# A change to a kernel

A Trainium2 kernel in raw Bass. Each change is traced through the code before it is run; then its result is given, and at the end why.

## The inputs

From the reference program:

~~~python
kernel_name = 'mk_adaln_d1_jaxref_r8_7c9596'
~~~

The reference program's inputs, by name, type and shape:

~~~text
L0_attn_x: float32 [4, 1024, 128]
L0_attn_W_q: float32 [128, 128]
L0_attn_W_k: float32 [128, 128]
L0_attn_W_v: float32 [128, 128]
L0_attn_W_o: float32 [128, 128]
L0_attn_gn_weight: float32 [128]
L0_attn_gn_bias: float32 [128]
L0_ffn_router_w: float32 [8, 128]
L0_ffn_router_b: float32 [8]
L0_ffn_w1: float32 [8, 512, 128]
L0_ffn_b1: float32 [8, 512]
L0_ffn_w2: float32 [8, 128, 512]
L0_ffn_b2: float32 [8, 128]
L0_ffn_ln_w: float32 [128]
L0_ffn_ln_b: float32 [128]
L0_c: float32 [4, 128]
L0_wmod: float32 [128, 768]
~~~

## The kernel

This version passes the check below. Parts that the changes do not touch are left out, as marked.

~~~python
from contextlib import ExitStack
import numpy as np
import concourse.bass as bass
from concourse import mybir
F32 = mybir.dt.float32
I32 = mybir.dt.int32
ACT = mybir.ActivationFunctionType
ALU = mybir.AluOpType
AX = mybir.AxisListType
P = 128
HEADS = 16
DH = P // HEADS
BATCHES = 4
SEQ = 1024
TILES = BATCHES * SEQ // P
TPB = SEQ // P
C = 64
CPT = P // C
GROUPS = 4
HPG = HEADS // GROUPS
HALF = HEADS // 2
POOL_HEADS = 10
LANE = 64 + DH
EXPERTS = 8
FF = 512
FC = FF // P
TOKENS = TILES * P
TOP_K = 2
SLOTS = 256
NS = SLOTS // P
REGION = TOKENS + SLOTS
NOWHERE = 8 * TOKENS
ROW = P + 2
WIDE = 4
RING = 4
STEPS = TOP_K * TOKENS // SLOTS + EXPERTS - 1
ROUNDS = -(-STEPS // RING)
LAST_ROUND = STEPS - RING * (ROUNDS - 1)
EPS = 1e-5
EPS_FFN = 1e-12
STAGES = 16
AB_STEPS = TILES + STAGES
PEELED = 2
def shape_constants():
    gamma = 1.0 - 2.0 ** (-5.0 - np.arange(HEADS, dtype=np.float64))
    head = np.arange(P) // DH
    j, i = np.arange(C)[:, None], np.arange(C)[None, :]
    decay = np.where(i >= j, gamma[:, None, None] ** np.maximum(i - j, 0), 0.0) / np.sqrt(DH)
    decay = np.tile(decay.transpose(1, 0, 2).reshape(C, HEADS * C), (CPT, 1))
    qdec = np.tile(gamma[head][:, None] ** (i + 1) / np.sqrt(DH), (1, CPT))
    chunk = np.arange(TILES * CPT)
    tables = {
# ... lines 53 to 57 left out
        "kdec": np.tile(gamma[head][None, :] ** (C - 1 - j), (CPT, 1)),
# ... lines 59 to 62 left out
        "region": np.tile(REGION * np.arange(EXPERTS)[None, :], (P, 1)),
        "token": np.arange(P)[:, None] + P * np.arange(TILES)[None, :],
        "rank": np.tile(np.arange(EXPERTS, 0, -1.0)[None, :], (P, 1)),
# ... lines 66 to 68 left out
def plan_tables():
    e = np.arange(EXPERTS)
    tables = {
        "fill": np.tile(SLOTS * np.arange(TOKENS // SLOTS), EXPERTS),
        "upto": (e[None, :] <= e[:, None]).ravel(),
        "step": np.repeat(np.arange(STEPS), EXPERTS),
        "index": np.arange(STEPS),
        "start": REGION * e,
    }
    return {k: np.ascontiguousarray(v, np.float32) for k, v in tables.items()}
WEIGHTS = [("wqT", P), ("wkT", P), ("wvT", P), ("wkT2", P), ("woT", P), ("wmod", 6 * P), ("cT", BATCHES),
           ("gn_w", 1), ("gn_b", 1), ("rwT", EXPERTS), ("r_b", EXPERTS), ("ln_w", P), ("ln_b", P)]
EXPERT_COLS = FF + FC * P + FC + P
def offsets(widths):
    at, out = 0, {}
    for name, n in widths:
        out[name] = (at, at + n)
        at += n
    return out, at
def build(nc, x, weights, consts, experts, plan, out):
# ... lines 89 to 91 left out
    dispatch = nc.dram_tensor("dispatch", (EXPERTS * REGION + SLOTS, ROW), F32).ap()
    returned = nc.dram_tensor("returned", (TOP_K * TOKENS, P), F32).ap()
    with ExitStack() as ctx:
        def sb(name, cols, parts=P, dtype=F32):
            return ctx.enter_context(nc.sbuf_tensor(name, [parts, cols], dtype))
        def sem(name):
            return ctx.enter_context(nc.semaphore(name))
        CONST = sb("CONST", const_cols)
        WGT = sb("WGT", weight_cols)
        def const(name):
            return CONST[:, const_at[name][0]:const_at[name][1]]
        def wgt(name):
            return WGT[:, weight_at[name][0]:weight_at[name][1]]
        X = sb("X", TILES * P)
        YT = sb("YT", TILES * P)
        ROWS = [sb(f"ROWS_{k}", TILES * ROW) for k in range(TOP_K)]
# ... lines 108 to 118 left out
        MOD = sb("MOD", BATCHES * 4 * P)
        gate = sb("gate", 2 * BATCHES * P)
        WOG = sb("WOG", BATCHES * P)
        LNW, LNB = sb("LNW", BATCHES * P), sb("LNB", BATCHES * P)
# ... lines 123 to 125 left out
        hT = [sb(f"hT_{p}", P) for p in range(2)]
        QK = [sb(f"QK_{p}", 2 * P) for p in range(2)]
        Qm = [sb(f"Qm_{p}", HEADS * P) for p in range(2)]
        Qd = [sb(f"Qd_{p}", P) for p in range(2)]
        V = [sb(f"V_{p}", GROUPS * HPG * LANE) for p in range(2)]
        Kd = [sb(f"Kd_{p}", P) for p in range(2)]
        PR = [sb(f"PR_{p}", HEADS * C) for p in range(2)]
        UM = sb("UM", CPT * P)
        STATE = [sb(f"STATE_{n}", GROUPS * 64) for n in range(2 * CPT)]
        yn = [sb(f"yn_{g}", WIDE * P) for g in range(2)]
        hn = [sb(f"hn_{g}", WIDE * P) for g in range(2)]
        h2 = [sb(f"h2_{g}", WIDE * P) for g in range(2)]
        h2t = [sb(f"h2t_{g}", WIDE * P) for g in range(2)]
        BE = TPB * EXPERTS
        route = sb("route", 4 * BE)
        CHOSEN = [sb(f"CHOSEN_{n}", 2 * BE) for n in range(4)]
        CHOSEN_BEFORE = sb("CHOSEN_BEFORE", EXPERTS)
        topv = sb("topv", 4 * TPB)
        slotf = sb("slotf", TOP_K * TPB)
        SLOT = sb("SLOT", TOP_K * TILES, dtype=I32)
        PLAN = sb("PLAN", plan_cols, 1)
        plan_w = sb("plan_w", 4 * EXPERTS + 2 * STEPS * EXPERTS + 4 * STEPS + EXPERTS * (TOKENS // SLOTS), 1)
        STEP_START = sb("STEP_START", STEPS, 1, I32)
        STEP_EXPERT = sb("STEP_EXPERT", STEPS, 1, I32)
        FILLED = sb("FILLED", EXPERTS, 1, I32)
        PADDING = sb("PADDING", NS * ROW)
        IN = [sb(f"IN_{r}", NS * ROW) for r in range(RING)]
        EW = [sb(f"EW_{r}", EXPERT_COLS) for r in range(RING)]
        DEST = [sb(f"DEST_{p}", NS, dtype=I32) for p in range(2)]
        INT = [sb(f"INT_{p}", SLOTS) for p in range(2)]
        HID = [sb(f"HID_{f}", SLOTS) for f in range(FC)]
        RES = [sb(f"RES_{p}", SLOTS) for p in range(2)]
        tick = sb("tick", 2)
        BACK = [buffer[:, 0:TOP_K * WIDE * P] for buffer in PR + V]
        fin = [Qm[g // 4][:, g % 4 * WIDE * P:(g % 4 + 1) * WIDE * P] for g in range(TILES // WIDE)]
        fstat = sb("fstat", TILES * 6)
        bank = [ctx.enter_context(nc.psum_tensor(f"bank{n}", [P, 512], F32)) for n in range(8)]
        BB, QB, KB, YB = bank[0], bank[1], bank[2], bank[3]
        TB, GM = QB[:, 2 * P:3 * P], QB[:, 3 * P:3 * P + 2]
        SC = bank[4:8]
        x_loaded = [sem(f"x_loaded{b}") for b in range(BATCHES)]
        decay_loaded, gm_read = sem("decay_loaded"), sem("gm_read")
        const_loaded, wgt_loaded = sem("const_loaded"), sem("wgt_loaded")
        dve_chain, act_step, pool_step, silu_ready = sem("dve_chain"), sem("act_step"), sem("pool_step"), sem("silu_ready")
        tick_done = sem("tick_done")
        var_ready, rstd_ready = sem("var_ready"), sem("rstd_ready")
        mod_ready, mod_read = sem("mod_ready"), sem("mod_read")
        h0_ready, h0T_ready, hT_ready = sem("h0_ready"), sem("h0T_ready"), sem("hT_ready")
        qk_ps, qk_ready, kv_ready, qm_ready = sem("qk_ps"), sem("qk_ready"), sem("kv_ready"), sem("qm_ready")
        qm2_ready = sem("qm2_ready")
        kvs_ready, qd_ready = sem("kvs_ready"), sem("qd_ready")
        sc_ready, p_ready = sem("sc_ready"), sem("p_ready")
        u_ready, um_ready, s_ready = sem("u_ready"), sem("um_ready"), sem("s_ready")
        y_ready, YT_ready = sem("y_ready"), sem("YT_ready")
        ystat_ready = sem("ystat_ready")
        gmean_ready, gm_ready, gn_ready = sem("gmean_ready"), sem("gm_ready"), sem("gn_ready")
        yn_ready, att_ready, x2_ready = sem("yn_ready"), sem("att_ready"), sem("x2_ready")
        n2_ready, m2_ready, h2_ready = sem("n2_ready"), sem("m2_ready"), sem("h2_ready")
        h2T_ready, h2t_ready, lg_ready, lg_read = sem("h2T_ready"), sem("h2t_ready"), sem("lg_ready"), sem("lg_read")
        row_ready, exp_in, exp_out = sem("row_ready"), sem("exp_in"), sem("exp_out")
        chosen_ready, rank_ready, rank_read = sem("chosen_ready"), sem("rank_ready"), sem("rank_read")
        slot_ready, scattered, padded = sem("slot_ready"), sem("scattered"), sem("padded")
        plan_loaded, count_ready, plan_ready = sem("plan_loaded"), sem("count_ready"), sem("plan_ready")
        in_loaded = [sem(f"in_loaded{r}") for r in range(RING)]
        ew_loaded = [sem(f"ew_loaded{r}") for r in range(RING)]
        inT_ps, inT_ready, dest_ready = sem("inT_ps"), sem("inT_ready"), sem("dest_ready")
        hid_ps, hid_ready, moe_ready, res_ready = sem("hid_ps"), sem("hid_ready"), sem("moe_ready"), sem("res_ready")
        sum_ready = sem("sum_ready")
        sent_back = [sem(f"sent_back{p}") for p in range(2)]
        back_loaded = [sem(f"back_loaded{r}") for r in range(4)]
        total_ready = sem("total_ready")
        shift2_ready = sem("shift2_ready")
        sum_ps, shift_ready = sem("sum_ps"), sem("shift_ready")
        fin_a, fin_b, fin_ready, fin_late = sem("fin_a"), sem("fin_b"), sem("fin_ready"), sem("fin_late")
        stored = sem("stored")
        BY_POOL = TILES // WIDE - 2
        block = ctx.enter_context(nc.Block())
        def need(eng, s, value):
            if isinstance(value, int) and value <= 0:
                return
            eng.wait_ge(s, value)
        def phases_a_b(eng, step, stage, early=None):
            def peeled(t, n):
                step(t, t % 2)
                if early:
                    early(n)
            for t in range(PEELED):
                peeled(t, t)
            with eng.Fori(PEELED // 2, (TPB - PEELED) // 2) as pair:
# ... lines 215 to 223 left out
        def stages(stage, t):
            if isinstance(t, int):
                for b in sorted(range(BATCHES), reverse=(t >= TILES)):
                    if 0 <= t - TPB * (b + 1) < STAGES:
                        stage(b, t - TPB * (b + 1))
        def expert_loop(eng, step):
            for r in range(RING):
                step(r, r)
            with eng.Fori(1, ROUNDS - 1) as turn:
                for r in range(RING):
                    step(RING * turn + r, r)
            for r in range(LAST_ROUND):
                step(RING * (ROUNDS - 1) + r, r)
        def cols(tensor, t, n=P):
            return tensor[:, t * n:(t + 1) * n] if isinstance(t, int) else tensor[:, bass.ds(t * n, n)]
        def last_tile(t):
            return isinstance(t, int) and t == TILES - 1
        def near_end(t):
            return isinstance(t, int) and t >= TILES - 2
        @block.sync
        def _(sp):
# ... lines 245 to 254 left out
            def load_weights(i, r):
                need(sp, res_ready, i - RING + 1)
                e = sp.value_load(cols(STEP_EXPERT, i, 1), min_val=0, max_val=EXPERTS - 1)
                sp.dma_start(EW[r][:, :], experts[bass.ds(e, 1)].rearrange("a p n -> p (a n)")).then_inc(ew_loaded[r], 16)
            def load_rows(i, r):
                start = sp.value_load(cols(STEP_START, i, 1), min_val=0, max_val=EXPERTS * REGION)
                if isinstance(i, int) and i == 0:
                    sp.wait_ge(padded, 16 * (EXPERTS + 1))
                    sp.wait_ge(scattered, 16 * TOP_K * TILES)
                sp.dma_start(IN[r][:, :].rearrange("p (n d) -> p n d", d=ROW),
                             dispatch[bass.ds(start, SLOTS), :].rearrange("(n p) d -> p n d", p=P))\
                  .then_inc(in_loaded[r], 16)
            def load_step(i, r):
                if not (isinstance(i, int) and i < RING):
                    load_weights(i, r)
                load_rows(i, r)
            sp.wait_ge(plan_ready, 3)
            for r in range(RING):
                load_weights(r, r)
            expert_loop(sp, load_step)
            for p in range(2):
                sp.wait_ge(sent_back[p], 16 * NS * ((STEPS + 1 - p) // 2))
            back_v = returned.rearrange("(k g n p) d -> g p k n d", k=TOP_K, n=WIDE, p=P)
            out_v = out.rearrange("b (g n p) d -> (b g) p n d", n=WIDE, p=P)
            def load_back(g):
                need(sp, sum_ps, g - 3)
                dst = BACK[g % 4].rearrange("p (k n d) -> p k n d", k=TOP_K, d=P)
                for k in range(TOP_K):
                    sp.dma_start(dst[:, k], back_v[g][:, k]).then_inc(back_loaded[g % 4], 16)
            def store(g):
                if g < BY_POOL:
                    sp.wait_ge(fin_ready, g + 1)
                else:
                    sp.wait_ge(fin_late, g + 1 - BY_POOL)
                sp.dma_start(out_v[g], fin[g].rearrange("p (n d) -> p n d", d=P)).then_inc(stored, 16)
# ... lines 290 to 295 left out
        def _(pool):
# ... lines 297 to 310 left out
            def rsqrt(dst, src):
                step[0] += 1
                pool.wait_ge(var_ready, step[0])
                n = dst.shape[1]
                nc.gpsimd.tensor_tensor(dst, src, minus_half[:, 0:n], ALU.pow).then_inc(rstd_ready, 1)
            def rsqrt_tiles(dst, b):
                at = slice(b * TPB, (b + 1) * TPB)
                rsqrt(dst[:, at], var[:, at])
            rsqrt_tiles(rstd1, 0)
            def queries(u, p):
                need(pool, qk_ready, u + 1)
                need(pool, sc_ready, 2 * (u - 1))
                nc.gpsimd.tensor_tensor(Qm[p][:, 0:POOL_HEADS * P].rearrange("p (h i) -> p h i", i=P),
                                        QK[p][:, 0:P].unsqueeze(1).broadcast_to((P, POOL_HEADS, P)),
                                        const("of_head")[:, 0:POOL_HEADS].unsqueeze(2)
                                        .broadcast_to((P, POOL_HEADS, P)), ALU.mult).then_inc(qm_ready, 1)
                need(pool, y_ready, u - 1)
                first = isinstance(u, int) and u % TPB == 0
                nc.gpsimd.tensor_tensor(Qd[p][:, :], QK[p][:, 0:P], const("qdec_first" if first else "qdec"),
                                        ALU.mult).then_inc(qd_ready, 1)
            def a_step(t, p):
                if not last_tile(t):
                    queries(t + 1, 1 - p)
            def early(n):
                if n + 1 < BATCHES:
                    rsqrt_tiles(rstd1, n + 1)
# ... lines 337 to 358 left out
            def send_back(i, r):
                p = r % 2
                need(pool, tick_done, i)
                need(pool, res_ready, i + 1)
                nc.gpsimd.tensor_tensor(tick[:, 0:1], tick[:, 1:2], tick[:, 1:2], ALU.add).then_inc(tick_done, 1)
                for n in range(NS):
                    nc.gpsimd.indirect_dma_start(
                        returned, bass.IndirectOffsetOnAxis(DEST[p][:, n:n + 1], 0),
                        RES[p][:, n * P:(n + 1) * P], None,
                        bounds_check=TOP_K * TOKENS - 1, oob_is_err=False).then_inc(sent_back[p], 16)
            expert_loop(pool, send_back)
            def add_residual(g):
                pool.wait_ge(fin_b, g + 1)
                nc.gpsimd.tensor_tensor(fin[g], fin[g], YT[:, g * WIDE * P:(g + 1) * WIDE * P], ALU.add)\
                    .then_inc(fin_ready, 1)
# ... lines 374 to 379 left out
        def _(act):
            act.wait_ge(wgt_loaded, 16)
            nc.scalar.activation(silu[:, 0:BATCHES], wgt("cT"), ACT.Exp, scale=-1.0).then_inc(act_step, 1)
            def front(u, p):
                need(act, h0T_ready, u + 1)
                need(act, kv_ready, u - 1)
                nc.scalar.activation(hT[p][:, :], TB[:, 0:P], ACT.Identity, bias=cols(shiftT, u, 1),
                                     scale=cols(scaleT, u, 1)).then_inc(hT_ready, 1)
            def queries_keys(u, p):
                need(act, qk_ps, u + 1)
                need(act, sc_ready, 2 * (u - 1))
                need(act, qd_ready, u - 1)
                nc.scalar.activation(QK[p][:, :], QB[:, 0:2 * P], ACT.Copy).then_inc(qk_ready, 1)
                need(act, qk_ready, u + 1)
                for h in range(POOL_HEADS, HEADS):
                    last = nc.scalar.activation(Qm[p][:, h * P:(h + 1) * P], QK[p][:, 0:P], ACT.Copy,
                                                scale=const("of_head")[:, h:h + 1])
                last.then_inc(qm2_ready, 1)
            def y_back(t):
                need(act, y_ready, t + 1)
                for g in range(GROUPS):
                    for c in range(CPT):
                        src = YB[64 * (g % 2) + 32 * c:64 * (g % 2) + 32 * (c + 1), g // 2 * C:(g // 2 + 1) * C]
                        dst = cols(YT[32 * g:32 * (g + 1), :], 2 * t + c, C)
                        last = nc.scalar.activation(dst, src, ACT.Copy)
                last.then_inc(YT_ready, 1)
            def step(t, p):
                stages(b_first, t)
                if not last_tile(t):
                    queries_keys(t + 1, 1 - p)
                stages(b_stage, t)
                if not near_end(t):
                    front(t + 2, p)
                stages(b_last, t)
                y_back(t)
            def norm_y(g, b):
                act.wait_ge(gn_ready, b + 1)
                need(act, att_ready, g - 1)
                for n in range(WIDE):
                    last = nc.scalar.activation(yn[g % 2][:, n * P:(n + 1) * P], cols(YT, g * WIDE + n), ACT.Identity,
                                                bias=gsc[:, 4 * b:4 * b + 1], scale=gsc[:, 4 * b + 3:4 * b + 4])
                last.then_inc(yn_ready, 1)
            def normalise_x2(b, p):
                act.wait_ge(shift2_ready, b + 1)
                need(act, h2_ready, 2 * (b - 1) + p + 1)
                for n in range(WIDE):
                    t = b * TPB + p * WIDE + n
                    last = nc.scalar.activation(hn[p][:, n * P:(n + 1) * P], cols(X, t), ACT.Identity,
                                                bias=cols(mean2, t, 1), scale=cols(rstd2, t, 1))
                last.then_inc(n2_ready, 1)
            def h2_back(g, p):
                act.wait_ge(h2T_ready, g + 1)
                need(act, lg_ready, g // 2)
                nc.scalar.activation(h2t[p][:, :], BB[:, :], ACT.Copy).then_inc(h2t_ready, 1)
            def row_copies(g, p):
                for k in range(TOP_K):
                    dst = ROWS[k][:, g * WIDE * ROW:(g + 1) * WIDE * ROW].rearrange("p (n d) -> p n d", d=ROW)
                    nc.scalar.activation(dst[:, :, 0:P], h2[p][:, :].rearrange("p (n d) -> p n d", d=P), ACT.Copy)\
                        .then_inc(row_ready, 1)
            def b_first(b, s):
                if s in (8, 9):
                    h2_back(2 * b + s - 8, s - 8)
                if s == 11:
                    act.wait_ge(exp_in, b + 1)
                    nc.scalar.activation(topv[:, 3 * TPB:4 * TPB], topv[:, 2 * TPB:3 * TPB], ACT.Exp)\
                        .then_inc(exp_out, 1)
            def b_stage(b, s):
                if s in (3, 4):
                    norm_y(2 * b + s - 3, b)
                if s in (6, 7):
                    normalise_x2(b, s - 6)
                if s in (8, 9):
                    row_copies(2 * b + s - 8, s - 8)
            def b_last(b, s):
                if s == 1:
                    act.wait_ge(gm_ready, b + 1)
                    nc.scalar.activation(gsc[:, 4 * b:4 * b + 2], GM, ACT.Copy).then_inc(gm_read, 1)
            act.wait_ge(const_loaded, 16)
            act.wait_ge(mod_read, 2)
            front(0, 0)
            queries_keys(0, 0)
            front(1, 1)
            phases_a_b(act, step, None)
            for t in range(TILES, AB_STEPS):
                stages(b_first, t)
                stages(b_stage, t)
                stages(b_last, t)
            padding = PADDING[:, :].rearrange("p (n d) -> p n d", d=ROW)
            act.wait_ge(plan_ready, 1)
            for e in range(EXPERTS):
                end = act.value_load(FILLED[0:1, e:e + 1], min_val=e * REGION, max_val=e * REGION + TOKENS)
                act.dma_start(dispatch[bass.ds(end, SLOTS), :].rearrange("(n p) d -> p n d", p=P), padding)\
                   .then_inc(padded, 16)
            act.dma_start(dispatch[EXPERTS * REGION:, :].rearrange("(n p) d -> p n d", p=P), padding)\
               .then_inc(padded, 16)
            def gelu(i, r):
                for f in range(FC):
                    need(act, hid_ps, i * FC + f + 1)
                    if f == 0:
                        need(act, moe_ready, i)
                    nc.scalar.activation(HID[f][:, :], bank[f][:, 0:SLOTS], ACT.Gelu,
                                         bias=EW[r][:, FF + FC * P + f:FF + FC * P + f + 1]).then_inc(hid_ready, 1)
            expert_loop(act, gelu)
            for b in range(BATCHES):
                act.wait_ge(shift_ready, b + 1)
                for g in (2 * b, 2 * b + 1):
                    for n in range(WIDE):
                        t = g * WIDE + n
                        last = nc.scalar.activation(fin[g][:, n * P:(n + 1) * P], bank[g][:, n * P:(n + 1) * P],
                                                    ACT.Identity, bias=cols(mean1, t, 1), scale=cols(rstd1, t, 1))
                    last.then_inc(fin_a, 1)
        @block.tensor
        def _(pe):
            mm = nc.tensor.matmul
            pe.wait_ge(wgt_loaded, 16)
            pe.wait_ge(silu_ready, 1)
            for n in range(2):
                mm(BB[:, n * BATCHES:(n + 1) * BATCHES], wgt("wmod")[:, n * P:(n + 1) * P],
                   silu[:, 2 * BATCHES:3 * BATCHES], start=True, stop=True, skip_group_check=True)\
                    .then_inc(mod_ready, 1)
            for b in range(BATCHES):
                mm(SC[b][:, :], cols(silu_bc, b), wgt("wmod")[:, 2 * P:6 * P],
                   start=True, stop=True).then_inc(mod_ready, 1)
            def transpose_in(u, p):
                need(pe, h0_ready, u + 1)
                need(pe, hT_ready, u)
                need(pe, qk_ready, u)
                nc.tensor.transpose(TB, h0[p][:, :], const("ident")).then_inc(h0T_ready, 1)
            def project_qk(u, p):
                need(pe, hT_ready, u + 1)
                need(pe, qk_ready, u)
                if isinstance(u, int):
                    need(pe, gm_read, (u - 3) // TPB)
                mm(QB[:, 0:P], wgt("wqT"), hT[p][:, :], start=True, stop=True)
                mm(QB[:, P:2 * P], wgt("wkT"), hT[p][:, :], start=True, stop=True, skip_group_check=True)\
                    .then_inc(qk_ps, 1)
            def project_kv(u, p):
                need(pe, kvs_ready, u)
                need(pe, um_ready, u)
                mm(KB[:, 0:2 * P], hT[p][:, :], WGT[:, weight_at["wvT"][0]:weight_at["wkT2"][1]],
                   start=True, stop=True, skip_group_check=True).then_inc(kv_ready, 1)
            def scores(t, p):
                need(pe, qm_ready, t + 1)
                q = Qm[p][:, :].rearrange("p (h i) -> p h i", i=P)
                for s in range(2):
                    if s == 1:
                        need(pe, qm2_ready, t + 1)
                    need(pe, p_ready, 2 * (t - 2) + s + 1)
                    for c in range(CPT):
                        at = slice(c * C, (c + 1) * C)
                        last = mm(SC[2 * p + s][at, :], QK[p][:, P + c * C:P + (c + 1) * C],
                                  q[:, s * HALF:(s + 1) * HALF, at], start=True, stop=True)
                    last.then_inc(sc_ready, 1)
            def state_update(t, p):
                need(pe, kvs_ready, t + 1)
                need(pe, um_ready, t)
                values = V[p][:, :].rearrange("p (h c) -> p h c", c=LANE)
                for c in range(CPT):
                    last = mm(KB[:, (2 + c) * P:(3 + c) * P], Kd[p][:, :], values[:, :, 32 * c:32 * c + DH],
                              start=True, stop=True, skip_group_check=True)
                last.then_inc(u_ready, 1)
            def outputs(t, p):
                need(pe, YT_ready, t)
                need(pe, qd_ready, t + 1)
                need(pe, s_ready, 2 * t + 1)
                out_at = lambda g: (slice(64 * (g % 2), 64 * (g % 2 + 1)), slice(g // 2 * C, (g // 2 + 1) * C))
                for s in range(2):
                    for c in range(CPT):
                        for g in (2 * s, 2 * s + 1):
                            rows, at = out_at(g)
                            mm(YB[rows, at], STATE[2 * p + c][:, 64 * g:64 * (g + 1)], Qd[p][:, c * C:(c + 1) * C],
                               start=(c == 0), stop=False, skip_group_check=True)
                    need(pe, p_ready, 2 * t + s + 1)
                    for a in range(HPG):
                        for g in (2 * s, 2 * s + 1):
                            rows, at = out_at(g)
                            col, h = g * HPG * LANE + 64 * a, g * HPG + a
                            last = mm(YB[rows, at], V[p][:, col:col + 64], PR[p][:, h * C:(h + 1) * C],
                                      start=False, stop=(a == HPG - 1), skip_group_check=True)
                last.then_inc(y_ready, 1)
            def step(t, p):
                if not last_tile(t):
                    project_qk(t + 1, 1 - p)
                state_update(t, p)
                scores(t, p)
                if not last_tile(t):
                    project_kv(t + 1, 1 - p)
                stages(b_first, t)
                if not near_end(t):
                    transpose_in(t + 2, p)
                stages(b_stage, t)
                outputs(t, p)
            def attend(b, p):
                g = 2 * b + p
                pe.wait_ge(yn_ready, g + 1)
                if p == 0:
                    need(pe, rank_read, b)
                else:
                    pe.wait_ge(x2_ready, g)
                for n in range(WIDE):
                    last = mm(BB[:, n * P:(n + 1) * P], yn[p][:, n * P:(n + 1) * P], cols(WOG, b), start=True,
                              stop=True, skip_group_check=True)
                last.then_inc(att_ready, 1)
            def h2_transpose(b, p):
                g = 2 * b + p
                pe.wait_ge(h2_ready, g + 1)
                if p == 0:
                    pe.wait_ge(x2_ready, g + 2)
                else:
                    pe.wait_ge(h2t_ready, g)
                for n in range(WIDE):
                    at = slice(n * P, (n + 1) * P)
                    last = nc.tensor.transpose(BB[:, at], h2[p][:, at], const("ident"))
                last.then_inc(h2T_ready, 1)
            def b_first(b, s):
                if s == 1:
                    pe.wait_ge(gmean_ready, b + 1)
                    pe.wait_ge(qk_ready, min(TPB * (b + 1) + 3, TILES))
                    mm(GM, const("head_mean"), gn[:, 2 * b:2 * b + 2], start=True, stop=True, skip_group_check=True)\
                        .then_inc(gm_ready, 1)
            def b_stage(b, s):
# ... lines 601 to 604 left out
                if s == 9:
                    pe.wait_ge(h2t_ready, 2 * b + 2)
                    for t in range(TPB):
                        at = t % WIDE * P
                        last = mm(BB[:, t * EXPERTS:(t + 1) * EXPERTS], h2t[t // WIDE][:, at:at + P], wgt("rwT"),
                                  start=True, stop=True, skip_group_check=True)
                    last.then_inc(lg_ready, 1)
                if s == 11:
                    pe.wait_ge(chosen_ready, b + 1)
                    need(pe, total_ready, b)
                    mm(BB[:, 0:BE], const("before"), CHOSEN[0][:, BE:], start=True, stop=False)
                    mm(BB[:, 0:BE], const("ones"), CHOSEN[3][:, BE - EXPERTS:2 * BE - EXPERTS], start=False, stop=False)
                    mm(BB[:, 0:BE], const("ones"), CHOSEN_BEFORE[:, :].unsqueeze(1).broadcast_to((P, TPB, EXPERTS)),
                       start=False, stop=True).then_inc(rank_ready, 1)
            pe.wait_ge(const_loaded, 16)
            pe.wait_ge(mod_read, 2)
            transpose_in(0, 0)
            project_qk(0, 0)
            project_kv(0, 0)
            transpose_in(1, 1)
            pe.wait_ge(mod_read, 2 + BATCHES)
            pe.wait_ge(pool_step, 15)
            phases_a_b(pe, step, None)
            for t in range(TILES, AB_STEPS):
                stages(b_first, t)
                stages(b_stage, t)
            pe.wait_ge(total_ready, BATCHES)
            mm(bank[6][:, 0:EXPERTS], const("ones"), CHOSEN_BEFORE[:, :], start=True, stop=True)\
                .then_inc(count_ready, 1)
            pe.wait_ge(plan_ready, 3)
            def transpose_rows(r):
                for n in range(NS):
                    last = nc.tensor.transpose(bank[4 + r % 2][:, n * P:(n + 1) * P], IN[r][:, n * ROW:n * ROW + P],
                                               const("ident"))
                last.then_inc(inT_ps, 1)
            def expert_step(i, r):
                p = r % 2
                for f in range(FC):
                    if f == 0:
                        need(pe, inT_ready, i + 1)
                    need(pe, hid_ready, (i - 1) * FC + f + 1)
                    mm(bank[f][:, 0:SLOTS], EW[r][:, f * P:(f + 1) * P], INT[p][:, :], start=True, stop=True)\
                        .then_inc(hid_ps, 1)
            def second_layer(i, r):
                p = r % 2
                need(pe, res_ready, i - 1)
                for n in range(NS):
                    for f in range(FC):
                        if n == 0:
                            need(pe, hid_ready, i * FC + f + 1)
                        last = mm(bank[6 + p][:, n * P:(n + 1) * P], HID[f][:, n * P:(n + 1) * P],
                                  EW[r][:, FF + f * P:FF + (f + 1) * P], start=(f == 0), stop=(f == FC - 1),
                                  skip_group_check=True)
                last.then_inc(moe_ready, 1)
            def loaded(s, r, turn):
                pe.wait_ge(s[r], 16 * (turn + 1))
            def ring_round(turn, last):
                size = LAST_ROUND if last else RING
                for r in range(size):
                    i = RING * turn + r
                    loaded(ew_loaded, r, turn)
                    expert_step(i, r)
                    if not (last and r == size - 1):
                        rn = (r + 1) % RING
                        loaded(in_loaded, rn, turn + (r == RING - 1))
                        transpose_rows(rn)
                    second_layer(i, r)
            loaded(in_loaded, 0, 0)
            transpose_rows(0)
            ring_round(0, False)
            with pe.Fori(1, ROUNDS - 1) as turn:
                ring_round(turn, False)
            ring_round(ROUNDS - 1, True)
            pe.wait_ge(sum_ready, STEPS)
            for g in range(TILES // WIDE):
                rows = ROWS[0][:, g * WIDE * ROW:(g + 1) * WIDE * ROW].rearrange("p (n d) -> p n d", d=ROW)
                mm(bank[g][:, :], const("ident"), rows[:, :, 0:P], start=True, stop=False)
            for g in range(TILES // WIDE):
                pe.wait_ge(back_loaded[g % 4], 16 * TOP_K * (g // 4 + 1))
                for k in range(TOP_K):
                    last = mm(bank[g][:, :], const("ident"), BACK[g % 4][:, k * WIDE * P:(k + 1) * WIDE * P],
                              start=False, stop=(k == TOP_K - 1))
                last.then_inc(sum_ps, 1)
        @block.vector
        def _(dve):
            v = nc.vector
            chain = [0]
            def link(ins):
                chain[0] += 1
                ins.then_inc(dve_chain, 1)
                dve.wait_ge(dve_chain, chain[0])
            def moments(stats, mean, variance, tmp, eps, sign=1.0):
                s = stats.rearrange("p (t s) -> p t s", s=6)
                link(v.tensor_tensor(tmp, s[:, :, 1], s[:, :, 4], ALU.subtract))
                link(v.tensor_tensor(mean, s[:, :, 1], s[:, :, 4], ALU.add))
                link(v.tensor_scalar(mean, mean, 0.5 * sign, None, ALU.mult))
                link(v.tensor_tensor(tmp, tmp, tmp, ALU.mult))
                link(v.tensor_tensor(variance, s[:, :, 2], s[:, :, 5], ALU.add))
                link(v.tensor_scalar(variance, variance, 1.0 / P, eps, ALU.mult, ALU.add))
                v.scalar_tensor_tensor(out=variance, in0=tmp, scalar=0.25, in1=variance, op0=ALU.mult,
                                       op1=ALU.add).then_inc(var_ready, 1)
            def per_batch(ap):
                return ap.unsqueeze(2).broadcast_to((P, BATCHES, TPB))
# ... lines 708 to 714 left out
            def first_stats(b):
                dve.wait_ge(x_loaded[b], 16)
                for t in range(b * TPB, (b + 1) * TPB):
                    last = v.bn_stats(cols(stat, t, 6), cols(X, t))
                link(last)
                at = slice(b * TPB, (b + 1) * TPB)
                moments(stat[:, b * TPB * 6:(b + 1) * TPB * 6], mean1[:, at], var[:, at], half[:, at], EPS)
            first_stats(0)
# ... lines 723 to 730 left out
            def clamp_gate(k):
                g = mod[:, :, k, :]
                hi = gate[:, BATCHES * P:].rearrange("p (b d) -> p b d", b=BATCHES)
                link(v.scalar_tensor_tensor(out=hi, in0=g, scalar=-1.0, in1=g, op0=ALU.mult, op1=ALU.max))
                link(v.tensor_scalar(hi, hi, 0.25, None, ALU.max))
                link(v.tensor_scalar(three(gate), g, 0.0, 2.0, ALU.is_ge, ALU.mult))
                link(v.scalar_tensor_tensor(out=gate[:, 0:BATCHES * P], in0=gate[:, 0:BATCHES * P], scalar=-1.0,
                                            in1=gate[:, BATCHES * P:], op0=ALU.add, op1=ALU.mult))
# ... lines 739 to 752 left out
            def normalise(u, p):
                need(dve, h0T_ready, u - 1)
                v.tensor_scalar(h0[p][:, :], cols(X, u), cols(mean1, u, 1), cols(rstd1, u, 1), ALU.subtract,
                                ALU.mult).then_inc(h0_ready, 1)
            def keys_values(u, p):
                need(dve, y_ready, u - 1)
                need(dve, kv_ready, u + 1)
                for c in range(CPT):
                    rows = slice(c * C, (c + 1) * C)
                    v.tensor_copy(V[p][rows, :].rearrange("p (h c) -> p h c", c=LANE)[:, :, 32 * c:32 * c + DH],
                                  KB[rows, 0:P].rearrange("p (h d) -> p h d", d=DH))
                v.tensor_tensor(Kd[p][:, :], KB[:, P:2 * P], const("kdec"), ALU.mult).then_inc(kvs_ready, 1)
            def mask(t, p):
                for s in range(2):
                    need(dve, sc_ready, 2 * t + s + 1)
                    if s == 0:
                        need(dve, y_ready, t - 1)
                    at = slice(s * HALF * C, (s + 1) * HALF * C)
                    v.tensor_tensor(PR[p][:, at], SC[2 * p + s][:, :], const("decay")[:, at], ALU.mult)\
                     .then_inc(p_ready, 1)
# ... lines 773 to 790 left out
            def y_stats(t):
                v.bn_stats(cols(ystat, t, 6), cols(YT, t)).then_inc(ystat_ready, 1)
            def step(t, p):
                if not near_end(t):
                    normalise(t + 2, p)
                state(t, p)
                need(dve, YT_ready, t)
                mask(t, p)
                if not last_tile(t):
                    keys_values(t + 1, 1 - p)
                if not (isinstance(t, int) and t == 0):
                    y_stats(t - 1)
# ... lines 803 to 818 left out
            def head_variance(b):
                dve.wait_ge(gm_read, b + 1)
                link(v.tensor_tensor(var_h(b), mean_h(b), mean_h(b), ALU.mult))
                link(v.tensor_tensor(var_h(b), square_h(b), var_h(b), ALU.subtract))
                v.tensor_scalar(var_h(b), var_h(b), EPS, None, ALU.add).then_inc(var_ready, 1)
            def norm_affine(b):
                dve.wait_ge(rstd_ready, BATCHES + 2 * b + 1)
                link(v.tensor_scalar(rstd_h(b), rstd_h(b), wgt("gn_w"), None, ALU.mult))
                link(v.tensor_tensor(mean_h(b), mean_h(b), rstd_h(b), ALU.mult))
                v.tensor_scalar(mean_h(b), mean_h(b), -1.0, wgt("gn_b"), ALU.mult, ALU.add).then_inc(gn_ready, 1)
# ... lines 829 to 848 left out
            def hidden(b, p):
                g = 2 * b + p
                dve.wait_ge(n2_ready, g + 1)
                v.tensor_tensor(four(hn[p][:, :]), four(hn[p][:, :]), all4(cols(MOD, 4 * b + 2)), ALU.mult)\
                 .then_inc(m2_ready, 1)
                dve.wait_ge(m2_ready, g + 1)
                need(dve, h2T_ready, g - 1)
                need(dve, row_ready, TOP_K * (g - 1))
                v.tensor_tensor(four(h2[p][:, :]), four(hn[p][:, :]), all4(cols(MOD, 4 * b + 1)), ALU.add)\
                 .then_inc(h2_ready, 1)
            def first_of_largest(logits, value, onehot):
                link(v.tensor_reduce(value, logits, AX.X, ALU.max))
                link(v.tensor_tensor(onehot, logits, wide(value), ALU.is_equal))
                link(v.tensor_tensor(onehot, onehot, over(const("rank")), ALU.mult))
                link(v.tensor_reduce(per_tile(2), onehot, AX.X, ALU.max))
                link(v.tensor_tensor(onehot, over(const("rank")), wide(per_tile(2)), ALU.is_equal))
            def first_choice(b):
                dve.wait_ge(lg_ready, b + 1)
                v.tensor_tensor(te(0), BB[:, 0:BE].rearrange("p (t e) -> p t e", e=EXPERTS), over(wgt("r_b")),
                                ALU.add).then_inc(lg_read, 1)
                dve.wait_ge(lg_read, b + 1)
                first_of_largest(te(0), per_tile(0), te(1))
                link(v.scalar_tensor_tensor(out=te(2), in0=te(1), scalar=-3.0e38, in1=te(0), op0=ALU.mult,
                                            op1=ALU.add))
            def second_choice(b):
                first_of_largest(te(2), per_tile(1), te(3))
                v.tensor_tensor(per_tile(2), per_tile(1), per_tile(0), ALU.subtract).then_inc(exp_in, 1)
                need(dve, rank_ready, b)
                link(v.tensor_tensor(CHOSEN[0][:, BE:], route[:, BE:2 * BE], route[:, 3 * BE:4 * BE], ALU.add))
                for n in range(3):
                    back = EXPERTS << n
                    ins = v.tensor_tensor(CHOSEN[n + 1][:, BE:], CHOSEN[n][:, BE:], CHOSEN[n][:, BE - back:2 * BE - back],
                                          ALU.add)
                    if n < 2:
                        link(ins)
                ins.then_inc(chosen_ready, 1)
# ... lines 885 to 902 left out
            def b_stage(b, s):
                work = {0: head_moments, 1: head_variance, 2: norm_affine, 9: first_choice, 10: second_choice,
                        11: weights_and_slots}
                if s in work:
                    work[s](b)
                if s in (4, 5):
                    residual(b, s - 4)
                if s in (6, 7):
                    hidden(b, s - 6)
# ... lines 912 to 924 left out
            for name, n in [("count", EXPERTS), ("steps", EXPERTS), ("upto", EXPERTS), ("end", EXPERTS),
                            ("past", STEPS * EXPERTS), ("spent", STEPS * EXPERTS), ("expert", STEPS),
                            ("start", STEPS), ("used", STEPS), ("skip", STEPS), ("begun", EXPERTS * (TOKENS // SLOTS))]:
                work[name] = plan_w[:, at:at + n]
                at += n
            table = lambda name: PLAN[:, plan_at[name][0]:plan_at[name][1]]
# ... lines 931 to 933 left out
            FS = TOKENS // SLOTS
            link(v.tensor_copy(work["count"], bank[6][0:1, 0:EXPERTS]))
            link(v.tensor_tensor(work["end"], work["count"], table("start"), ALU.add))
            v.tensor_copy(FILLED[:, :], work["end"]).then_inc(plan_ready, 1)
            link(v.tensor_tensor(pairs(work["begun"], FS), per_row(work["count"], FS), pairs(table("fill"), FS),
                                 ALU.is_gt))
            link(v.tensor_reduce(work["steps"], pairs(work["begun"], FS), AX.X, ALU.add))
            upto = work["past"][:, 0:EXPERTS * EXPERTS]
            link(v.tensor_tensor(pairs(upto, EXPERTS), pairs(table("upto"), EXPERTS), per_col(work["steps"], EXPERTS),
                                 ALU.mult))
            link(v.tensor_reduce(work["upto"], pairs(upto, EXPERTS), AX.X, ALU.add))
            link(v.tensor_tensor(pairs(work["past"], EXPERTS), pairs(table("step"), EXPERTS),
                                 per_col(work["upto"], STEPS), ALU.is_ge))
            link(v.tensor_tensor(pairs(work["spent"], EXPERTS), pairs(work["past"], EXPERTS),
                                 per_col(work["steps"], STEPS), ALU.mult))
            link(v.tensor_reduce(work["expert"], pairs(work["past"], EXPERTS), AX.X, ALU.add))
            link(v.tensor_reduce(work["skip"], pairs(work["spent"], EXPERTS), AX.X, ALU.add))
            link(v.tensor_tensor(work["start"], table("index"), work["skip"], ALU.subtract))
            link(v.tensor_scalar(work["used"], work["expert"], EXPERTS - 0.5, float(SLOTS), ALU.is_lt, ALU.mult))
            link(v.tensor_tensor(work["start"], work["start"], work["used"], ALU.mult))
            link(v.scalar_tensor_tensor(out=work["start"], in0=work["expert"], scalar=float(REGION), in1=work["start"],
                                        op0=ALU.mult, op1=ALU.add))
            link(v.tensor_scalar(work["expert"], work["expert"], float(EXPERTS - 1), None, ALU.min))
            v.tensor_copy(STEP_START[:, :], work["start"]).then_inc(plan_ready, 1)
            v.tensor_copy(STEP_EXPERT[:, :], work["expert"]).then_inc(plan_ready, 1)
            clamp_gate(3)
            link(v.tensor_tensor(three(LNW), three(gate), spread(wgt("ln_w")), ALU.mult))
            link(v.tensor_tensor(three(LNB), three(gate), spread(wgt("ln_b")), ALU.mult))
            y4 = YT[:, :].rearrange("p (b t d) -> p b t d", b=BATCHES, d=P)
            x4 = X[:, :].rearrange("p (b t d) -> p b t d", b=BATCHES, d=P)
            for b in range(BATCHES):
                link(v.tensor_tensor(y4[:, b], x4[:, b], cols(LNB, b).unsqueeze(1).broadcast_to((P, TPB, P)), ALU.add))
            def take_rows(r):
                p = r % 2
                v.tensor_copy(INT[p][:, :], bank[4 + p][:, 0:SLOTS]).then_inc(inT_ready, 1)
            def take_dest(i, r):
                p = r % 2
                need(dve, sent_back[p], (i - p) * 8 * NS)
                v.tensor_copy(DEST[p][:, :], IN[r][:, :].rearrange("p (n d) -> p n d", d=ROW)[:, :, P])\
                 .then_inc(dest_ready, 1)
                need(dve, moe_ready, i + 1)
                v.tensor_tensor(RES[p][:, :].rearrange("p (n d) -> p n d", d=P),
                                bank[6 + p][:, 0:SLOTS].rearrange("p (n d) -> p n d", d=P),
                                EW[r][:, FF + FC * P + FC:].unsqueeze(1).broadcast_to((P, NS, P)), ALU.add)\
                 .then_inc(sum_ready, 1)
                need(dve, sum_ready, i + 1)
                for n in range(NS):
                    w = n * ROW + P + 1
                    last = v.tensor_scalar(RES[p][:, n * P:(n + 1) * P], RES[p][:, n * P:(n + 1) * P],
                                           IN[r][:, w:w + 1], None, ALU.mult)
                last.then_inc(res_ready, 1)
            def c_step(i, r):
                if not (isinstance(i, int) and i == STEPS - 1):
                    need(dve, inT_ps, i + 2)
                    need(dve, hid_ps, FC * i)
                    take_rows((r + 1) % RING)
                take_dest(i, r)
            dve.wait_ge(inT_ps, 1)
            take_rows(0)
            expert_loop(dve, c_step)
            def sum_stats(g):
                dve.wait_ge(sum_ps, g + 1)
                for n in range(WIDE):
                    last = v.bn_stats(cols(fstat, g * WIDE + n, 6), bank[g][:, n * P:(n + 1) * P])
                return last
            def last_moments(b):
                at = slice(b * TPB, (b + 1) * TPB)
                moments(fstat[:, b * TPB * 6:(b + 1) * TPB * 6], mean1[:, at], var[:, at], half[:, at], EPS_FFN)
            def shift(b):
                at = slice(b * TPB, (b + 1) * TPB)
                dve.wait_ge(rstd_ready, 3 * BATCHES + b + 1)
                v.scalar_tensor_tensor(out=mean1[:, at], in0=mean1[:, at], scalar=-1.0, in1=rstd1[:, at],
                                       op0=ALU.mult, op1=ALU.mult).then_inc(shift_ready, 1)
            def scale(b):
                for g in (2 * b, 2 * b + 1):
                    dve.wait_ge(fin_a, g + 1)
                    v.tensor_tensor(four(fin[g]), four(fin[g]), all4(cols(LNW, b)), ALU.mult).then_inc(fin_b, 1)
            for b in range(BATCHES):
                sum_stats(2 * b)
                if b >= 1:
# ... lines 1014 to 1023 left out
def kernel(**inputs):
    import concourse.bacc as _bacc
    from concourse.bass_utils import run_bass_kernel_spmd as _run
    def arr(name):
        return np.ascontiguousarray(inputs[name])
    def rows(name):
        return np.tile(arr(name)[None, :], (P, 1))
# ... lines 1031 to 1038 left out
    experts = np.concatenate([
        w1.transpose(0, 2, 1),
        w2.transpose(0, 2, 1).reshape(EXPERTS, FC, P, P).transpose(0, 2, 1, 3).reshape(EXPERTS, P, FC * P),
        b1.reshape(EXPERTS, FC, P).transpose(0, 2, 1),
        np.broadcast_to(arr("L0_ffn_b2")[:, None, :], (EXPERTS, P, P))], axis=2)
    arrays = {
# ... lines 1045 to 1050 left out
    arrays = {k: np.ascontiguousarray(a) for k, a in arrays.items()}
    nc = _bacc.Bacc("TRN2", target_bir_lowering=False, num_devices=1)
    args = [nc.dram_tensor(k, a.shape, mybir.dt.from_np(a.dtype), kind="ExternalInput").ap() for k, a in arrays.items()]
    args.append(nc.dram_tensor("out", arrays["x"].shape, F32, kind="ExternalOutput").ap())
# ... lines 1055 to 1057 left out
~~~

## The check

Each version is built for the chip and then run in the instruction-level simulator with its race detector on. The run must end, and the outputs must be finite and agree with the reference within bounds. A version can fail by a data race, a semaphore race, a deadlock, NaN or inf, wrong values, a read of memory that it has not written, or a refusal by the build. The simulator fills memory that was never written with NaN and refuses most reads of bytes that still belong to an earlier tile.

## Change 1, to the kernel above

~~~diff
--- before.py
+++ after.py
@@ -3,6 +3,7 @@
 import concourse.bass as bass
 from concourse import mybir
 F32 = mybir.dt.float32
+F32R = mybir.dt.float32r
 I32 = mybir.dt.int32
 ACT = mybir.ActivationFunctionType
 ALU = mybir.AluOpType
@@ -144,7 +145,7 @@
         slotf = sb("slotf", TOP_K * TPB)
         SLOT = sb("SLOT", TOP_K * TILES, dtype=I32)
         PLAN = sb("PLAN", plan_cols, 1)
-        plan_w = sb("plan_w", 4 * EXPERTS + 2 * STEPS * EXPERTS + 4 * STEPS + EXPERTS * (TOKENS // SLOTS), 1)
+        plan_w = gate[0:1, :]
         STEP_START = sb("STEP_START", STEPS, 1, I32)
         STEP_EXPERT = sb("STEP_EXPERT", STEPS, 1, I32)
         FILLED = sb("FILLED", EXPERTS, 1, I32)
@@ -152,9 +153,12 @@
         IN = [sb(f"IN_{r}", NS * ROW) for r in range(RING)]
         EW = [sb(f"EW_{r}", EXPERT_COLS) for r in range(RING)]
         DEST = [sb(f"DEST_{p}", NS, dtype=I32) for p in range(2)]
-        INT = [sb(f"INT_{p}", SLOTS) for p in range(2)]
-        HID = [sb(f"HID_{f}", SLOTS) for f in range(FC)]
-        RES = [sb(f"RES_{p}", SLOTS) for p in range(2)]
+        ROW_HI = [sb(f"ROW_HI_{p}", SLOTS, dtype=F32R) for p in range(2)]
+        ROW_LO = [sb(f"ROW_LO_{p}", SLOTS, dtype=F32R) for p in range(2)]
+        W1_HI = [sb(f"W1_HI_{p}", FF, dtype=F32R)[:, :] for p in range(2)]
+        W1_LO = [sb(f"W1_LO_{p}", FF, dtype=F32R)[:, :] for p in range(2)]
+        HID = [yn[f // 2][:, f % 2 * SLOTS:(f % 2 + 1) * SLOTS] for f in range(FC)]
+        RES = [h2[p][:, 0:SLOTS] for p in range(2)]
         tick = sb("tick", 2)
         BACK = [buffer[:, 0:TOP_K * WIDE * P] for buffer in PR + V]
         fin = [Qm[g // 4][:, g % 4 * WIDE * P:(g % 4 + 1) * WIDE * P] for g in range(TILES // WIDE)]
@@ -190,7 +194,7 @@
         ew_loaded = [sem(f"ew_loaded{r}") for r in range(RING)]
         inT_ps, inT_ready, dest_ready = sem("inT_ps"), sem("inT_ready"), sem("dest_ready")
         hid_ps, hid_ready, moe_ready, res_ready = sem("hid_ps"), sem("hid_ready"), sem("moe_ready"), sem("res_ready")
-        sum_ready = sem("sum_ready")
+        sum_ready, w1_hi, w1_lo, row_hi = sem("sum_ready"), sem("w1_hi"), sem("w1_lo"), sem("row_hi")
         sent_back = [sem(f"sent_back{p}") for p in range(2)]
         back_loaded = [sem(f"back_loaded{r}") for r in range(4)]
         total_ready = sem("total_ready")
@@ -472,13 +476,20 @@
                    .then_inc(padded, 16)
             act.dma_start(dispatch[EXPERTS * REGION:, :].rearrange("(n p) d -> p n d", p=P), padding)\
                .then_inc(padded, 16)
+            def split_w1(i, r):
+                act.wait_ge(ew_loaded[r], (i - r) * (16 // RING) + 16)
+                need(act, hid_ps, (i - 1) * FC)
+                nc.scalar.activation(W1_HI[r % 2], EW[r][:, 0:FF], ACT.Copy).then_inc(w1_hi, 1)
             def gelu(i, r):
+                if not (isinstance(i, int) and i == STEPS - 1):
+                    split_w1(i + 1, (r + 1) % RING)
                 for f in range(FC):
                     need(act, hid_ps, i * FC + f + 1)
                     if f == 0:
                         need(act, moe_ready, i)
                     nc.scalar.activation(HID[f][:, :], bank[f][:, 0:SLOTS], ACT.Gelu,
                                          bias=EW[r][:, FF + FC * P + f:FF + FC * P + f + 1]).then_inc(hid_ready, 1)
+            split_w1(0, 0)
             expert_loop(act, gelu)
             for b in range(BATCHES):
                 act.wait_ge(shift_ready, b + 1)
@@ -641,9 +652,13 @@
                 p = r % 2
                 for f in range(FC):
                     if f == 0:
+                        need(pe, w1_lo, i + 1)
                         need(pe, inT_ready, i + 1)
                     need(pe, hid_ready, (i - 1) * FC + f + 1)
-                    mm(bank[f][:, 0:SLOTS], EW[r][:, f * P:(f + 1) * P], INT[p][:, :], start=True, stop=True)\
+                    at = slice(f * P, (f + 1) * P)
+                    mm(bank[f][:, 0:SLOTS], W1_HI[p][:, at], ROW_HI[p][:, :], start=True, stop=False)
+                    mm(bank[f][:, 0:SLOTS], W1_HI[p][:, at], ROW_LO[p][:, :], start=False, stop=False)
+                    mm(bank[f][:, 0:SLOTS], W1_LO[p][:, at], ROW_HI[p][:, :], start=False, stop=True)\
                         .then_inc(hid_ps, 1)
             def second_layer(i, r):
                 p = r % 2
@@ -963,9 +978,18 @@
             x4 = X[:, :].rearrange("p (b t d) -> p b t d", b=BATCHES, d=P)
             for b in range(BATCHES):
                 link(v.tensor_tensor(y4[:, b], x4[:, b], cols(LNB, b).unsqueeze(1).broadcast_to((P, TPB, P)), ALU.add))
-            def take_rows(r):
+            def split_w1(i, r):
+                need(dve, w1_hi, i + 1)
+                v.tensor_tensor(W1_LO[r % 2], EW[r][:, 0:FF], W1_HI[r % 2].bitcast(F32), ALU.subtract)\
+                 .then_inc(w1_lo, 1)
+            def take_rows(i, r):
                 p = r % 2
-                v.tensor_copy(INT[p][:, :], bank[4 + p][:, 0:SLOTS]).then_inc(inT_ready, 1)
+                need(dve, inT_ps, i + 1)
+                need(dve, hid_ps, FC * (i - 1))
+                v.tensor_copy(ROW_HI[p][:, :], bank[4 + p][:, 0:SLOTS]).then_inc(row_hi, 1)
+                need(dve, row_hi, i + 1)
+                v.tensor_tensor(ROW_LO[p][:, :], bank[4 + p][:, 0:SLOTS], ROW_HI[p][:, :].bitcast(F32), ALU.subtract)\
+                 .then_inc(inT_ready, 1)
             def take_dest(i, r):
                 p = r % 2
                 need(dve, sent_back[p], (i - p) * 8 * NS)
@@ -984,12 +1008,11 @@
                 last.then_inc(res_ready, 1)
             def c_step(i, r):
                 if not (isinstance(i, int) and i == STEPS - 1):
-                    need(dve, inT_ps, i + 2)
-                    need(dve, hid_ps, FC * i)
-                    take_rows((r + 1) % RING)
+                    split_w1(i + 1, (r + 1) % RING)
+                    take_rows(i + 1, (r + 1) % RING)
                 take_dest(i, r)
-            dve.wait_ge(inT_ps, 1)
-            take_rows(0)
+            split_w1(0, 0)
+            take_rows(0, 0)
             expert_loop(dve, c_step)
             def sum_stats(g):
                 dve.wait_ge(sum_ps, g + 1)
~~~

### Trace

1. Hunks in order.
- `F32R` is a new dtype name.
- `plan_w` becomes `gate[0:1, :]`, one partition of the existing [128, 1024] buffer.
- `INT` goes. `ROW_HI`, `ROW_LO` (256 columns) and `W1_HI`, `W1_LO` (512 columns) arrive, two of each, in F32R. `HID` moves onto `yn`, `RES` onto `h2`.
- Semaphores `w1_hi`, `w1_lo`, `row_hi` are added.
- ScalarE gains `split_w1`, called for step 0 and then for i+1 at the head of `gelu`.
- TensorE replaces one first-layer matmul by three, into banks 0 to 3, and waits `w1_lo`.
- VectorE gains `split_w1`, and `take_rows` becomes two instructions reading bank 4 or 5. The `inT_ps` and `hid_ps` waits move inside it.

2. Size of `plan_w`. STEPS = 2*4096/256 + 7 = 39. The need is 32 + 2*39*8 + 4*39 + 8*16 = 32 + 624 + 156 + 128 = 940 columns; `gate` has 2*4*128 = 1024. It fits. In order the parts are count 0:8, steps 8:16, upto 16:24, end 24:32, past 32:344, spent 344:656, expert 656:695, start 695:734, used 734:773, skip 773:812, begun 812:940.

3. Is `gate` live during the plan? `clamp_gate(3)` rewrites both halves of it after the plan, and `LNW` and `LNB` read only that new content. Earlier gate values feed work done before the plan, partly in lines left out; the plan runs only after the whole token phase. Each work part printed is written before it is read, so old gate data is not consumed.

4. Can `clamp_gate(3)` overwrite `expert` or `start` too soon? Its first write, `hi = gate[:, 512:]`, covers columns 656:734 on partition 0. The instructions just before it are the two `tensor_copy` into `STEP_START` and `STEP_EXPERT`, which carry `plan_ready` but no `link`. This is a write after a read on one engine. The Trainium skill describes VectorE as a strict FIFO whose operations pass one streaming pipe with a flush between them; its stale-data warning concerns a read after a write. The earlier instruction's reads precede the later one's writes. The later write of columns 0:512 follows a `link`. SP and ScalarE read `STEP_*` and `FILLED`, separate buffers, so the alias does not reach them.

5. `HID` over `yn`: four pieces of 256 columns in two 512-column buffers, no overlap. The last readers of `yn` are the `attend` matmuls. The first HID write, `gelu(0)`, waits `hid_ps >= 1`, posted by a matmul later in TensorE's program. The Trainium skill says MATMULs start and complete in program order, so the attend reads are over. `norm_y` wrote `yn` earlier on ScalarE itself. Rewrites still wait `moe_ready, i`.

6. `RES` over `h2`: the old readers are `h2_transpose` on TensorE and `row_copies` on ScalarE. The first RES write waits `moe_ready >= 1`. The second layer before it waits `hid_ready`, posted by a `gelu` behind `row_copies` in ScalarE's FIFO; `h2_transpose` precedes it on TensorE. Both are ordered. Reuse two steps later still passes `need(dve, sent_back[p], ...)`. `fin` lies on `Qm` and `BACK` on `PR` and `V`, so neither meets these aliases.

7. Space: removed are 8 buffers of 1024 bytes plus 3760, or 11952 bytes; added are 4*1024 + 4*2048 = 12288. Growth is 336 bytes, while some allocations are left out, so no total can be formed.

8. ScalarE's load wait: `(i - r) * (16 // RING) + 16`. At i=0, r=0 it is 16; at i=5, r=1 it is 32; at i=36, r=0 it is 160, the tenth load of slot 0. With `gelu` at r=3, the call is i+1=4(turn+1), r=0, giving 16(turn+1)+16. Can a later load fill the count? `load_weights(i+4)` waits `res_ready >= i+1`, which depends on `gelu(i)` and thus on `split_w1(i)` before it. Only one load per slot is open.

9. New reads of `EW`: ScalarE's is followed by `w1_hi`, VectorE's subtract waits for that, and TensorE waits `w1_lo`. Both reads of step i therefore finish before `res_ready` reaches i+1, the count that lets SP overwrite the slot. VectorE has no direct `ew_loaded` wait, but `w1_hi` follows ScalarE's.

10. Reuse of `W1_HI[p]`: step i waits `hid_ps >= (i-1)*4`, the total through step i-2. Since `hid_ps` is attached to the third matmul of each group, the two earlier ones are complete too. VectorE's read in step i-2 precedes it through `w1_lo`. `W1_LO[p]` is overwritten only after `w1_hi >= i+1`, which carries the same TensorE completion. For i=0 and 1 the count is nonpositive and there is no earlier user.

11. `take_rows(i)`: the old wait for i+1, `inT_ps, i+2` and `hid_ps, FC*i`, becomes `i+1` and `FC*(i-1)` with the shifted argument; these are identical. `row_hi` counts one per call, so `need(dve, row_hi, i + 1)` closes the read after write. `inT_ready` is on the second instruction, the last bank reader. TensorE waits that before any transpose reuses the bank: transpose i+2 follows `expert_step(i+1)`, which waited `inT_ready >= i+2`. Meanwhile transposes go to the other bank.

12. Deadlock, steady step: VectorE in `c_step(i)` waits `w1_hi >= i+2`. ScalarE posts it at the head of `gelu(i)`, after `gelu(i-1)`. That needs step i-1's matmuls and `moe_ready >= i-1`, whose split and row inputs came from VectorE's `c_step(i-2)`. The load for i+1 needs `res_ready >= i-2`, already posted. `take_rows(i+1)` needs the transpose after `expert_step(i)`, whose `w1_lo` and `inT_ready` inputs came from `c_step(i-1)`. `take_dest(i)` then needs `gelu(i)`, which is unblocked.

13. Ends of the loop. At the start ScalarE does split 0, VectorE subtracts and takes rows 0, TensorE starts; split 1 needs only slot 1's load. ROUNDS is 10 and LAST_ROUND 3, so i=38 has r=2; both extra splits are skipped there. Splits 0 through 38 run once each on both engines, 39 increments matching the largest wait of 39.

14. Operand legality and accumulation. Both operands of every new matmul are F32R with K=128, M=128, N=256, and the output is fp32 in one bank. All F32R tensors are written by ScalarE or VectorE under that dtype, so the rounding happens at the producer; the subtracts view the rounded bits through `bitcast(F32)`. `ROW_LO` takes only one input from PSUM. The flags are start, neither, stop, uninterrupted in one bank, and the next step's first matmul waits on the `hid_ready` for that bank. Further F32R build rules the Trainium skill does not say.

15. Values: hi*hi + hi*lo + lo*hi drops only lo*lo, and the low parts are exact remainders rounded once more. The error should sit far below plain rounding of either operand. Routing was fixed before this, so no expert choice can flip. The bias, gelu and second layer are unchanged.

16. No fault survives. The riskiest new access is the overwrite of `W1_HI` and `W1_LO` two steps later, closed by `need(act, hid_ps, (i - 1) * FC)` and the `w1_hi` wait. The remaining doubts are builder rules on F32R and the unlinked gate overwrite of step 4. The forecast is a pass.

Verdict before the run: it passes the check (chance of passing: 83 in 100).

### Result

The version failed with a data race.

~~~text
RaceCondition: Single-core race (core 0)
WRITE(gate) without proper synchronization with prior op READ(gate) which is DVE instruction #656, but this WRITE is only synchronized with DVE instructions through #654.
Prior Instruction I-5972 : DVE TensorCopy out=[dt.int32@STEP_EXPERT_set:[[39, 1], [1, 39]]] in=[dt.float32@gate_set+656:[[1024, 1], [1, 39]]]  update:S[plan_ready]++1
Current Instruction I-5973 : DVE TensorScalarPtr out=[dt.float32@gate_set+512:[[1024, 128], [1, 512]]] in=[dt.float32@MOD_set+384:[[2048, 128], [512, 4], [1, 128]], -1, dt.float32@MOD_set+384:[[2048, 128], [512, 4], [1, 128]]] op0=AluOpType.mult reverse0=False op1=AluOpType.max reverse1=False apply_transpose=False is_tensor_scalar_addr=False is_scalar_tensor_tensor=True is_tensor_tensor_scan=False negate_second_output=False  update:S[dve_chain]++1
~~~

## Trying a fix

The message pairs the read by the STEP_EXPERT copy, DVE #656, of gate columns 656:695 on partition 0 with I-5973, the first instruction of `clamp_gate(3)`, which writes columns 512:1024 on all partitions. That write is synchronized only through #654, the linked `ALU.min`. The two copies between them post `plan_ready`, and VectorE waits for neither. Step 4 saw this pair and excused it by queue order, which is no completion wait. `plan_w = gate[0:1, :]` set it off: before, the plan had its own buffer. The STEP_START copy has the same slip, reading 695:734. A repair must wait for both copies before `clamp_gate(3)`. FILLED, STEP_START and STEP_EXPERT each add one, so `plan_ready` at 3 covers all three reads and keeps the alias.

~~~diff
--- before.py
+++ after.py
@@ -972,4 +972,5 @@
             v.tensor_copy(STEP_START[:, :], work["start"]).then_inc(plan_ready, 1)
             v.tensor_copy(STEP_EXPERT[:, :], work["expert"]).then_inc(plan_ready, 1)
+            dve.wait_ge(plan_ready, 3)
             clamp_gate(3)
             link(v.tensor_tensor(three(LNW), three(gate), spread(wgt("ln_w")), ALU.mult))
~~~

VectorE now starts `clamp_gate(3)` only after all three plan copies have completed, so both gate reads are ordered. The wait cannot deadlock: the three increments come from earlier VectorE instructions, and `plan_ready` is not lowered in printed code. No space or other count changes. The remaining risk is a fault hidden behind this one, in the expert loop's new F32R matmuls or the yn and h2 aliases, whose printed waits appear closed. A pass is likely. Chance of passing: 90 in 100.

The patched version passed the check.

The run confirms the cause and the cure: one added completion wait, kept with the `gate` alias. It was not run on a chip. The `FILLED` read was already covered by the chain, so count 3 adds no needless order. Given up is any overlap of `clamp_gate(3)`'s first instruction with the copies. "A repair must wait" is too strong: scratch off the rewritten columns would also do. The printed code shows no further place to mend.

## Why change 1 failed

The rule comes from the message: a compute instruction's write needs a completion wait or an explicit drain that covers an earlier compute instruction's read of the same bytes, even when both are VectorE instructions. Queue order alone is not such a wait.

Before the change the same unlinked copies were safe, because `plan_w` had its own buffer and `clamp_gate(3)` wrote none of its bytes.

Harm on a chip is unclear. The Trainium skill's TensorE and PSUM pages give VectorE a strict FIFO; its VectorE page measures stale data for a read after a write, and also says that a next op that is not held starts earlier.

The trace in hindsight. Step 4 went wrong. It found the exact pair, noted that the copies carry `plan_ready` but no `link`, and concluded "The earlier instruction's reads precede the later one's writes." That took FIFO order and the flush as completion, and assumed that the check accepts them for a write after a read on VectorE.

The printed code gave the signal: in the plan VectorE waits after nearly every dependent write with `dve.wait_ge(dve_chain, chain[0])`, and the two final copies fall outside that chain. Finding the last wait before `hi` is written was enough.

Step 16 then wrote "No fault survives", called the reuse of `W1_HI` and `W1_LO` the riskiest access, and left the `gate` overwrite among "The remaining doubts" while forecasting a pass. The column sums in step 2, the bytes in step 7 and the counts in steps 8 to 13 recount correctly. The patched version's run showed no second fault.

To carry over. When a scratch buffer is moved onto one that is later rewritten, list its last readers and check that a semaphore wait or an explicit drain before the first overwrite of the bytes they read covers their completion, even where reader and writer are both VectorE instructions.
